# A change to a kernel

A Trainium2 kernel in raw Bass. Each change is traced through the code before it is run; then its result is given, and at the end why.

## The inputs

From the reference program:

~~~python
kernel_name = 'mk_cond_seq_d4_seqx_r4_53c734'
~~~

The reference program's inputs, by name, type and shape:

~~~text
x: float32 [32, 64, 512]
itok_B_17_1546: int32 [32]
itok_B_1_2: int32 [32]
_lenS: int32 [32]
L0_cond_Wq: float32 [512, 512]
L0_cond_Wk: float32 [512, 512]
L0_cond_Wv: float32 [512, 512]
L0_cond_Wp: float32 [512, 512]
L0_cond_bp: float32 [512]
L0_cond_cW1: float32 [512, 2048]
L0_cond_cb1: float32 [2048]
L0_cond_cW2: float32 [2048, 512]
L0_cond_cb2: float32 [512]
L0_cond_mW1: float32 [1024, 2048]
L0_cond_mb1: float32 [2048]
L0_cond_mW2: float32 [2048, 512]
L0_cond_mb2: float32 [512]
L1_cond_W_down: float32 [3, 512, 256]
L1_cond_b_down: float32 [3, 256]
L1_cond_W_up: float32 [3, 256, 512]
L1_cond_b_up: float32 [3, 512]
L1_cond_gamma: float32 [3, 512]
L1_cond_beta: float32 [3, 512]
L2_cond_Wq: float32 [512, 512]
L2_cond_Wk: float32 [512, 512]
L2_cond_Wv: float32 [512, 512]
L2_cond_Wp: float32 [512, 512]
L2_cond_bp: float32 [512]
L2_cond_cW1: float32 [512, 2048]
L2_cond_cb1: float32 [2048]
L2_cond_cW2: float32 [2048, 512]
L2_cond_cb2: float32 [512]
L2_cond_mW1: float32 [1024, 2048]
L2_cond_mb1: float32 [2048]
L2_cond_mW2: float32 [2048, 512]
L2_cond_mb2: float32 [512]
L3_cond_W_down: float32 [3, 512, 256]
L3_cond_b_down: float32 [3, 256]
L3_cond_W_up: float32 [3, 256, 512]
L3_cond_b_up: float32 [3, 512]
L3_cond_ln_w: float32 [3, 512]
L3_cond_ln_b: float32 [3, 512]
~~~

## The kernel

This version passes the check below. Parts that the changes do not touch are left out, as marked.

~~~python
from contextlib import ExitStack
import concourse.bass as bass
from concourse import mybir
F32 = mybir.dt.float32
F32R = mybir.dt.float32r
I32 = mybir.dt.int32
ALU = mybir.AluOpType
ACT = mybir.ActivationFunctionType
AX_X = mybir.AxisListType.X
P = 128
V = 512
KC = V // P
HID = 4 * V
BN = 256
ROLES = 3
BATCHES, SEQ = 32, 64
HALVES = 2
LAYERS = 2
PASSES = HALVES * LAYERS
T = BATCHES * SEQ // HALVES
NB = BATCHES // HALVES
TB = 512
NTB = T // TB
TILES = T // P
TPB = TB // P
GH = 256
MC = GH // P
NG = HID // GH
UNITS = 2 * NG
LOT = ROLES * KC * BN
RP = BN + 3 * V
SCALE = float(V) ** -0.5
EPS = 1e-5
CB1, MB1 = 0, HID // P
BP, CB2, MB2 = 2 * (HID // P), 2 * (HID // P) + KC, 2 * (HID // P) + 2 * KC
NBIAS = 2 * (HID // P) + 3 * KC
HI, LO = 0, 1
PRODUCTS = ((HI, HI), (HI, LO), (LO, HI))
P1, P2, P3, P4, P5, P6, P7 = range(7)
MADE = (P1, P5, P2, P6, P7, P4, P3)
PLACE = {i: n for n, i in enumerate(MADE)}
H00, H11, H10, H01 = range(4)
PLAIN = {(0, 0): P6, (0, 1): P7, (1, 0): P4, (1, 1): P3}
PLAIN_ORDER = (P6, P7, P4, P3)
QUADS = (H00, H10, H01, H11)
STRASSEN = UNITS - 2
BASE, KB = 16512, 1024
def cond_seq_kernel(nc, x_in, fuse_in, c1_in, c2_in, m1_in, m2_in, down_in, up_in, roles_in, bias_in, codes_in, role_in, out):
    with ExitStack() as ctx:
        def at(name, shape, dt, kb):
            return nc.alloc_sbuf_tensor_at(name, shape, dt, offset=BASE + int(kb * KB))
        def sem(name):
            return ctx.enter_context(nc.semaphore(name))
        fused = nc.dram_tensor("fused", (2 * LAYERS, P, 2 * KC * V), F32, kind="Internal").ap()
        xmid = nc.dram_tensor("xmid", (NTB, P, KC, TB), F32, kind="Internal").ap()
        XI, AC, AO, CO, HS, ZT, WT, CT = 0, 16, 32, 88, 144, 160, 168, 204
# ... lines 57 to 94 left out
        bias = at("bias", [P, LAYERS, NBIAS], F32, CT + 0.5)
# ... lines 96 to 103 left out
        stats = at("stats", [P, 2, 6], F32, CT + 2.375)
        mv = at("mv", [P, 2, 2], F32, CT + 2.4375)
# ... lines 106 to 108 left out
        psum = ctx.enter_context(nc.psum_tensor("psum", [P, 8, 512], F32))
# ... lines 110 to 123 left out
        def diagonal(h, c):
            return scores[batch_rows[h], :, c, h * SEQ:(h + 1) * SEQ]
        def a_halves(pair, f):
            return a_bank[pair][f][:, :].rearrange("p (i c q) -> p i c q", i=2, c=2)
        def a_part(b, pair, f):
            return acc[:, f, b * TB + pair * 256:b * TB + (pair + 1) * 256].rearrange("p (i q) -> p i q", i=2)
        def bank_a():
            return ps[0]
        def bank_b():
            return ps[1]
        def bank_c(u):
            return ps[6 + u % 2]
        d_out = ps[2:6]
        d_bank, u_bank, h_bank = [ps[6], ps[7]], [ps[0], ps[1], ps[5]], ps[2]
        back_bank = [ps[3], ps[4]] * (TILES // 2 - 1) + [ps[6], ps[7]]
        consts_in = sem("consts_in")
        x_loaded = [sem(f"x_loaded{b}") for b in range(NTB)]
        chunk_loaded = [sem(f"chunk_loaded{k}") for k in range(KC)]
        fuse_loaded = {n: [sem(f"fuse_loaded{n}_{o}") for o in range(2)] for n in range(1, 2 * LAYERS)}
        fuse_hi, fuse_lo, fuse_mm = sem("fuse_hi"), sem("fuse_lo"), sem("fuse_mm")
        fused_hi, fused_lo = sem("fused_hi"), sem("fused_lo")
        fuse_stored = [sem(f"fuse_stored{w}") for w in range(2)]
        fw_loaded = [sem(f"fw_loaded{w}") for w in range(2)]
        made = sem("made")
        codes_ready, oh_ready = sem("codes_ready"), sem("oh_ready")
        xs_hi, xs_lo = sem("xs_hi"), sem("xs_lo")
        t_done, t_hi, t_lo = sem("t_done"), sem("t_hi"), sem("t_lo")
        v_done, v_hi, v_lo = sem("v_done"), sem("v_hi"), sem("v_lo")
        s_done, s_half, ss_done, mx_done, sm_ready, ex_done = (sem(n) for n in ("s_done", "s_half", "ss_done", "mx_done", "sm_ready", "ex_done"))
        rs_done, ri_done, p_zeroed, p_ready = sem("rs_done"), sem("ri_done"), sem("p_zeroed"), sem("p_ready")
        pt_done, pt_hi, pt_lo = sem("pt_done"), sem("pt_hi"), sem("pt_lo")
        pv_done, a_half, a_sum = sem("pv_done"), sem("a_half"), sem("a_sum")
        op_hi = [sem(f"op_hi{i}") for i in range(7)]
        op_lo = [sem(f"op_lo{i}") for i in range(7)]
        t_made = {i: sem(f"t_made{i}") for i in (P5, P6, P7, P4)}
        x12_hi, x12_lo, x12_used = sem("x12_hi"), sem("x12_lo"), sem("x12_used")
        quad_done = sem("quad_done")
        w1_loaded, w2_loaded, xp_loaded = sem("w1_loaded"), sem("w2_loaded"), sem("xp_loaded")
        s1_made, s2_made, s3_made, s4_made = (sem(f"s{i}_made") for i in (1, 2, 3, 4))
        s_hi = [sem(f"s_hi{i}") for i in range(7)]
        s_lo = [sem(f"s_lo{i}") for i in range(7)]
        d_hi, d_lo = sem("d_hi"), sem("d_lo")
        prod = [sem(f"prod{i}") for i in range(7)]
        p1_copied, u2_done, u3_done = sem("p1_copied"), sem("u2_done"), sem("u3_done")
        z22_done, z21_done, z12_done = sem("z22_done"), sem("z21_done"), sem("z12_done")
        h_hi = [sem(f"h_hi{i}") for i in range(4)]
        h_lo = [sem(f"h_lo{i}") for i in range(4)]
        dn_done, acc_done, xadd_done = sem("dn_done"), sem("acc_done"), sem("xadd_done")
        dw_loaded, dw_hi, dw_lo = sem("dw_loaded"), sem("dw_hi"), sem("dw_lo")
        uw_loaded, uw_hi, uw_lo = sem("uw_loaded"), sem("uw_hi"), sem("uw_lo")
        xz_zeroed, hz_zeroed, xc_done, xz_hi, xz_lo = (sem(n) for n in ("xz_zeroed", "hz_zeroed", "xc_done", "xz_hi", "xz_lo"))
        tr_done, dp_done, hp_done, hg_done = (sem(n) for n in ("tr_done", "dp_done", "hp_done", "hg_done"))
        th_done, hz_hi, hz_lo, up_done, y_done = (sem(n) for n in ("th_done", "hz_hi", "hz_lo", "up_done", "y_done"))
        st_done, ag_done, ve_done, rstd_done = (sem(n) for n in ("st_done", "ag_done", "ve_done", "rstd_done"))
        yn_done, g_done, b_done = sem("yn_done"), sem("g_done"), sem("b_done")
        bd_loaded = [sem(f"bd_loaded{s}") for s in range(2)]
        gb_loaded = [sem(f"gb_loaded{s}") for s in range(2)]
        tb_done, x_back = sem("tb_done"), sem("x_back")
        xm_stored = sem("xm_stored")
        stored = [sem(f"stored{s}") for s in range(4)]
        fuse_raw = [[fraw0[:, o, :] for o in range(2)], [fraw1[:, o, :] for o in range(2)]]
        fuse_parts = [[fpart0[:, o, :, :] for o in range(2)], [fpart1[:, o, :, :] for o in range(2)]]
        fuse_bank = [ps[0:4], ps[4:8]]
        def fuse_n(n):
            return 2 * (KC + n)
        def fused_w(w, part):
            return fw[:, w, part, :].rearrange("p (k n) -> p k n", k=KC)
        def kind_of(u):
            return u // NG
        def w_block(u, m, k):
            return (w1m if kind_of(u) else w1c)[:, 2 * m + k, :]
        def slot(u, i):
            return (wsm if kind_of(u) else wsc)[:, PLACE[i], :, :]
        def plain(u):
            return u % NG == 0
        def units(p, u, i=None):
            if i in PLAIN_ORDER or i is None:
                return UNITS * p + u
            return strassen(p, u)
        def strassen(p, u):
            return STRASSEN * p + u - (u > 0) - (u > NG)
        def quads(p, kind, h):
            return 4 * (2 * p + kind) + QUADS.index(h) + 1
        def w_source(u, i):
            n = 4 * P if kind_of(u) else 2 * P
            if plain(u):
                return {PLAIN[m, k]: w_block(u, m, k) for m in range(2) for k in range(2)}[i]
            return {P1: w_block(u, 0, 0), P5: comb[:, 0:n], P6: comb[:, 0:n], P2: w_block(u, 0, 1),
                    P7: w_block(u, 1, 0), P4: w_block(u, 1, 1), P3: w_block(u, 0, 1)}[i]
        def x_block(k, b):
            return acc[:, 2 * k:2 * k + 2, b * TB:(b + 1) * TB]
        def op_source(kind, i):
            if i in (P1, P2, P3):
                return {P1: x_block(0, 0), P2: x_block(1, 0), P3: x_block(1, 1)}[i]
            return (cop_raw if kind else aop_raw)[:, i, LO, :, :]
        def x12(kind):
            return cop[:, P7 if kind else P4, :, :, :]
        def plain_bank(kind):
            return {H00: ps[0], H10: ps[6], H01: ps[1], H11: ps[7]} if kind else {H00: ps[2], H10: ps[3], H01: ps[4], H11: ps[5]}
        def h_place(h):
            return {H00: (0, 0), H11: (1, 1), H10: (1, 0), H01: (0, 1)}[h]
        def h_source(h, u):
            if plain(u):
                return plain_bank(kind_of(u))[h]
            return {H00: bank_a(), H11: zt[:, 2, :], H10: zt[:, 0, :], H01: zt[:, 1, :]}[h]
        def h_raw(h):
            return zt[:, {H00: 3, H11: 2, H10: 0, H01: 1}[h], :]
        block = ctx.enter_context(nc.Block())
        @block.sync
        def _(sp):
            for k in range(KC):
                for o in range(2):
                    sp.dma_start(fuse_raw[0][o][:, k * V:(k + 1) * V], fuse_in[0, o, :, k * V:(k + 1) * V]).then_inc(chunk_loaded[k], 16)
            for n in range(1, 2 * LAYERS):
                if n >= 2:
                    sp.wait_ge(fuse_lo, fuse_n(n - 2))
                for o in range(2):
                    sp.dma_start(fuse_raw[n % 2][o], fuse_in[n, o]).then_inc(fuse_loaded[n][o], 16)
                if n == 1:
                    sp.dma_start(bias[:, :, :], bias_in).then_inc(consts_in, 16)
                    sp.dma_start(codes_i[:, :], codes_in).then_inc(consts_in, 16)
                    sp.dma_start(roles[:, :], role_in).then_inc(consts_in, 16)
                    for b in range(NTB):
                        sp.dma_start(x[:, :, b * TB:(b + 1) * TB], x_in[0, b]).then_inc(x_loaded[b], 16)
            for n in range(2 * LAYERS):
                sp.wait_ge(fused_lo, KC * (n + 1))
                sp.dma_start(fused[n], fw[:, n % 2, :, :].rearrange("p l n -> p (l n)").bitcast(F32)).then_inc(fuse_stored[n % 2], 16)
            sp.wait_ge(consts_in, 48)
            def load_role(layer, half, i, cols, loaded):
                sp.nop(nofuse=True)
                for b in range(2):
                    r = sp.value_load(roles[0:1, bass.ds(half * NB + 2 * i + b, 1)], min_val=0, max_val=ROLES - 1)
                    sp.dma_start(rolep[i % 2][b * SEQ:(b + 1) * SEQ, cols],
                                 roles_in[layer, bass.ds(r, 1), cols].to_broadcast([SEQ, cols.stop - cols.start])).then_inc(loaded[i % 2], 16)
            def one_pass(half, layer):
                p = 2 * half + layer
                first = UNITS * p
                def load_w1(u):
                    g = u % NG
                    if kind_of(u):
                        sp.dma_start(w1m[:, :, :].rearrange("p b n -> p (b n)"), m1_in[layer, g]).then_inc(w1_loaded, 16)
                    else:
                        sp.dma_start(w1c[:, :, :].rearrange("p b n -> p (b n)"), c1_in[layer, g]).then_inc(w1_loaded, 16)
                def load_w2(u):
                    g = u % NG
                    sp.dma_start(w2[:, :], (m2_in if kind_of(u) else c2_in)[layer, g]).then_inc(w2_loaded, 16)
                def load_bd(i):
                    if i >= 2:
                        sp.wait_ge(hp_done, 8 * p + i - 1)
                    load_role(layer, half, i, slice(0, BN), bd_loaded)
                def load_gb(i):
                    if i >= 2:
                        sp.wait_ge(b_done, 8 * p + i - 1)
                    load_role(layer, half, i, slice(BN, RP), gb_loaded)
                def store(i):
                    if layer == 1:
                        sp.wait_ge(b_done, 8 * p + i + 1)
                        sp.dma_start(out[half * T + i * P:half * T + (i + 1) * P, :], y[i % 4]).then_inc(stored[i % 4], 16)
# ... lines 282 to 334 left out
            for w in range(2):
                sp.wait_ge(fuse_stored[w], 16 * LAYERS)
            for s in range(4):
                sp.wait_ge(stored[s], 16 * HALVES * TILES // 4)
        @block.gpsimd
        def _(pool):
            nc.gpsimd.memset(ident[:, :], 0.0).then_inc(made, 1)
            nc.gpsimd.iota(feat[:, :], [[P, KC]], base=0, channel_multiplier=1,
                           allow_small_or_imprecise_dtypes=True).then_inc(made, 1)
            nc.gpsimd.memset(mhalf[:, :], -0.5).then_inc(made, 1)
            pool.wait_ge(made, 1)
            nc.gpsimd.affine_select(out=ident[:, :], in_=ident[:, :], compare_op=ALU.not_equal, fill=1.0,
                                    base=0, pattern=[[-1, P]], channel_multiplier=1).then_inc(made, 1)
            def combine(p, u):
                n, e = UNITS * p + u, strassen(p, u)
                st = w_source(u, P5)
                pool.wait_ge(w1_loaded, 16 * (n + 1))
                if e:
                    pool.wait_ge(s_lo[P6], n)
                    pool.wait_ge(s4_made, e)
                nc.gpsimd.tensor_tensor(st, w_block(u, 1, 0), w_block(u, 1, 1), ALU.add).then_inc(s1_made, 1)
                pool.wait_ge(s1_made, e + 1)
                nc.gpsimd.tensor_tensor(w_block(u, 1, 0), w_block(u, 0, 0), w_block(u, 1, 0), ALU.subtract).then_inc(s3_made, 1)
                pool.wait_ge(s_lo[P5], e + 1)
                nc.gpsimd.tensor_tensor(st, st, w_block(u, 0, 0), ALU.subtract).then_inc(s2_made, 1)
                pool.wait_ge(s_lo[P2], e + 1)
                pool.wait_ge(s2_made, e + 1)
                nc.gpsimd.tensor_tensor(w_block(u, 0, 1), w_block(u, 0, 1), st, ALU.subtract).then_inc(s4_made, 1)
            for half in range(HALVES):
                for layer in range(LAYERS):
                    p = 2 * half + layer
                    pool.wait_ge(xs_lo, 2 * KC * p + 1)
                    nc.gpsimd.memset(pblk, 0.0).then_inc(p_zeroed, 1)
                    for u in range(UNITS):
                        if not plain(u):
                            combine(p, u)
                    for s in range(2):
                        pool.wait_ge(dn_done, 8 * UNITS * (p + 1) - 4 + 4 * s)
                        nc.gpsimd.memset(xz[:, s, :, :, 1, :].rearrange("p l k t -> p (l k) t").bitcast(F32), 0.0).then_inc(xz_zeroed, 1)
                    for a in (HI, LO):
                        for s in range(2):
                            nc.gpsimd.memset(hz[:, s, a, :, 1, :].bitcast(F32), 0.0).then_inc(hz_zeroed, 1)
                    for i in range(TILES):
                        e, s = 8 * p + i, i % 2
                        pool.wait_ge(ve_done, e + 1)
                        nc.gpsimd.tensor_tensor(rstd[:, s, :], veps[:, s, :], mhalf[:, :], ALU.pow).then_inc(rstd_done, 1)
                        pool.wait_ge(gb_loaded[s], 32 * (4 * p + i // 2 + 1))
                        pool.wait_ge(yn_done, e + 1)
                        nc.gpsimd.tensor_tensor(y[i % 4], y[i % 4], rolep[s][:, BN + V:BN + 2 * V], ALU.mult).then_inc(g_done, 1)
                        pool.wait_ge(g_done, e + 1)
                        nc.gpsimd.tensor_tensor(y[i % 4], y[i % 4], rolep[s][:, BN + 2 * V:BN + 3 * V], ALU.add).then_inc(b_done, 1)
                    if layer == 1:
                        for s in range(4):
                            pool.wait_ge(stored[s], 16 * (TILES // 4) * (half + 1))
        @block.tensor
        def _(pe):
            pe.wait_ge(made, 4)
            def product(out, pairs, start=True, stop=True, reopened=False):
                n, total = 0, 3 * len(pairs)
                for lhs, rhs, wait in pairs:
                    if wait is not None:
                        pe.wait_ge(*wait)
                    for a, b in PRODUCTS:
                        mm = nc.tensor.matmul(out, lhs(a), rhs(b), start=(start and n == 0), stop=(stop and n == total - 1),
                                              skip_group_check=reopened)
                        n += 1
                return mm
            for n in range(20):
                nc.tensor.transpose(ps[7][:, 0:P], ident[:, :], ident[:, :])
            for k in range(KC):
                pe.wait_ge(fuse_lo, 2 * (k + 1))
                u, w = fuse_parts[0]
                for c in range(KC):
                    mm = product(fuse_bank[0][c][:, :], [(lambda a: u[:, a, k * V + c * P:k * V + (c + 1) * P],
                                                          lambda a: w[:, a, k * V:(k + 1) * V], None)], k == 0, k == KC - 1)
                    if k == KC - 1:
                        mm.then_inc(fuse_mm, 1)
            for n in range(1, 2 * LAYERS):
                pe.wait_ge(fuse_lo, fuse_n(n))
                u, w = fuse_parts[n % 2]
                for c in range(KC):
                    if n >= 2:
                        pe.wait_ge(fused_lo, KC * (n - 2) + c + 1)
                    product(fuse_bank[n % 2][c][:, :], [
                        (lambda a, k=k: u[:, a, k * V + c * P:k * V + (c + 1) * P], lambda a, k=k: w[:, a, k * V:(k + 1) * V], None)
                        for k in range(KC)]).then_inc(fuse_mm, 1)
            pe.wait_ge(consts_in, 48)
            def weights_here(p, w):
                if p == 0:
                    pe.wait_ge(fused_lo, KC * (3 + w))
                else:
                    pe.wait_ge(fw_loaded[w], 16 * p)
            def attention(p, half, layer, b):
# ... lines 428 to 430 left out
                for j in range(KC):
# ... lines 432 to 437 left out
                    product(t_bank[j][:, :], [
                        (lambda a, k=k: fused_w(0, a)[:, k, j * P:(j + 1) * P], lambda c, k=k: xs[:, c, k, cols],
                         (xs_lo, 8 * p + KC * b + k + 1) if j == 0 else None) for k in range(KC)]).then_inc(t_done, 1)
                    if b == 0 and layer == 1 and j % 2:
                        turn_back(p - 1, half, TILES - 2 + j // 2)
                if b == 0:
                    pe.wait_ge(t_lo, 8 * p + 1)
                def values(i):
                    if b == 1 and i < 2:
                        pe.wait_ge(a_sum, 16 * p + 4 + i + 1)
                    if i >= 2:
                        pe.wait_ge(v_lo, 8 * p + TPB * b + i - 1)
                    product(v_bank[i % 2][:, :], [
                        (lambda a, k=k: xs[:, a, k, b * TB + i * P:b * TB + (i + 1) * P], lambda c, k=k: fused_w(1, c)[:, k, :], None)
                        for k in range(KC)]).then_inc(v_done, 1)
                def all_scores():
# ... lines 454 to 457 left out
                    for i in range(TPB):
                        out = s_bank[i // 2][:, (i % 2) * 256:(i % 2 + 1) * 256]
                        tile = slice(b * TB + i * P, b * TB + (i + 1) * P)
                        for j in range(KC):
# ... lines 462 to 465 left out
                            mm = nc.tensor.matmul(out[:, 0:P], tq[:, j // 2, LO, j % 2, i * P:(i + 1) * P], xs[:, HI, j, tile],
                                                  start=False, stop=(j == KC - 1))
                    mm.then_inc(s_done, 1)
                values(0)
                all_scores()
# ... lines 471 to 473 left out
                for i in range(TPB):
                    mm = nc.tensor.transpose(pt_bank[:, i * P:(i + 1) * P], pblk[:, i, :], ident[:, :])
                mm.then_inc(pt_done, 1)
                values(3)
                pe.wait_ge(pt_lo, 2 * p + b + 1)
                for pair in range(2):
                    pe.wait_ge(v_lo, 8 * p + TPB * b + 2 * pair + 2)
                    for f in range(KC):
                        for i in range(2 * pair, 2 * pair + 2):
# ... lines 483 to 485 left out
                            mm = nc.tensor.matmul(out[:, 0:P], val[:, LO, v_cols], val[:, HI, p_cols], start=False, stop=True)
                        mm.then_inc(pv_done, 1)
            def block_products(p, u, h, which, last):
                n, kind = UNITS * p + u, kind_of(u)
# ... lines 490 to 510 left out
                def tokens(k):
                    if b == 0:
                        return ops[:, (P1, P2)[k], :, :, :]
                    return ops[:, P3, :, :, :] if k else x12(which)
# ... lines 515 to 559 left out
            def terms(p, u, *which):
                for i in which:
                    if kind_of(u):
                        term(p, u, i, 0, False)
                        term(p, u, i, 1, True)
                    else:
                        term(p, u, i, 0, True)
# ... lines 567 to 600 left out
            def tile_roles(half, i):
                pe.nop(nofuse=True)
                return [pe.value_load(roles[0:1, bass.ds(half * NB + 2 * i + b, 1)], min_val=0, max_val=ROLES - 1)
                        for b in range(2)]
            def front(p, half, i):
# ... lines 606 to 616 left out
                for b in range(2):
                    for k in range(KC):
                        for a, c in PRODUCTS:
# ... lines 620 to 622 left out
                            n += 1
                mm.then_inc(dp_done, 1)
                if i >= 3:
                    pe.wait_ge(y_done, e - 2)
                for k in range(KC):
                    mm = nc.tensor.matmul(u_bank[i % 3][:, k * P:(k + 1) * P], xc[s][:, k, :], ident[:, :], start=(k == 0), stop=False,
                                          is_transpose=True)
                mm.then_inc(tr_done, 1)
                return r
            def turn_h(p, i):
                e, s = 8 * p + i, i % 2
                pe.wait_ge(hg_done, e + 1)
                if i == 0:
                    pe.wait_ge(acc_done, 8 * UNITS * (p + 1))
                else:
                    pe.wait_ge(hz_lo, e)
                for k in range(2):
                    mm = nc.tensor.transpose(h_bank[:, k * P:(k + 1) * P], hg[s][:, k * P:(k + 1) * P], ident[:, :])
                mm.then_inc(th_done, 1)
            def adapter_up(p, i, r):
                e, s = 8 * p + i, i % 2
# ... lines 644 to 648 left out
                for b in range(2):
                    for k in range(2):
                        for a, c in PRODUCTS:
# ... lines 652 to 654 left out
                            n += 1
                mm.then_inc(up_done, 1)
            def turn_back(p, half, i):
                pe.wait_ge(b_done, 8 * p + i + 1)
                if 2 <= i < TILES - 2:
                    pe.wait_ge(x_back, 8 * half + i - 1)
                for k in range(KC):
                    mm = nc.tensor.transpose(back_bank[i][:, k * P:(k + 1) * P], y[i % 4][:, k * P:(k + 1) * P], ident[:, :])
                mm.then_inc(tb_done, 1)
            for half in range(HALVES):
                for layer in range(LAYERS):
# ... lines 666 to 669 left out
                    r = {i: front(p, half, i) for i in range(2)}
                    turn_h(p, 0)
                    for i in range(TILES):
                        if i + 2 < TILES:
                            r[i + 2] = front(p, half, i + 2)
                        if i + 1 < TILES:
                            turn_h(p, i + 1)
                        if layer == 0 and 2 <= i < TILES - 1:
                            turn_back(p, half, i - 2)
                        adapter_up(p, i, r.pop(i))
                    if layer == 0:
                        turn_back(p, half, TILES - 3)
        @block.scalar
        def _(act):
            def operands(n):
                if n == 0:
                    for k in range(KC):
                        act.wait_ge(chunk_loaded[k], 32)
                        for o in range(2):
                            cols = slice(k * V, (k + 1) * V)
                            nc.scalar.activation(fuse_parts[0][o][:, HI, cols], fuse_raw[0][o][:, cols], ACT.Copy).then_inc(fuse_hi, 1)
                    return
                if n >= 2:
                    act.wait_ge(fuse_mm, KC * (n - 1))
                for o in range(2):
                    act.wait_ge(fuse_loaded[n][o], 16)
                    nc.scalar.activation(fuse_parts[n % 2][o][:, HI, :], fuse_raw[n % 2][o], ACT.Copy).then_inc(fuse_hi, 1)
            def results(n):
                for c in range(KC):
                    act.wait_ge(fuse_mm, KC * n + c + 1)
                    if n >= 2 and c == 0:
                        act.wait_ge(fuse_stored[n % 2], 16)
                    nc.scalar.activation(fw[:, n % 2, HI, c * V:(c + 1) * V], fuse_bank[n % 2][c][:, :], ACT.Copy).then_inc(fused_hi, 1)
            def split_block(p, half, layer, b, k):
                if layer == 0:
                    act.wait_ge(x_loaded[b], 16 * (half + 1))
                else:
                    act.wait_ge(x_back, 8 * half + TPB * (b + 1))
                if p == 0:
                    act.wait_ge(fuse_mm, KC * 3)
                cols = slice(b * TB, (b + 1) * TB)
                nc.scalar.activation(xs[:, HI, k, cols], x[:, k, cols], ACT.Copy).then_inc(xs_hi, 1)
            for n in range(3):
                operands(n)
# ... lines 714 to 721 left out
            def back(half, i):
                act.wait_ge(tb_done, 8 * half + i + 1)
                nc.scalar.activation(x[:, :, i * P:(i + 1) * P], back_bank[i][:, :].rearrange("p (k t) -> p k t", k=KC),
                                     ACT.Copy).then_inc(x_back, 1)
            def attention(p, half, layer, b):
                for j in range(KC):
                    act.wait_ge(t_done, 8 * p + KC * b + j + 1)
                    nc.scalar.activation(tq[:, j // 2, HI, j % 2, :], t_bank[j][:, :], ACT.Copy).then_inc(t_hi, 1)
                    if b == 0 and layer == 1 and j % 2:
                        back(half, TILES - 2 + j // 2)
                def values(i):
                    act.wait_ge(v_done, 8 * p + TPB * b + i + 1)
                    if b == 0 and i == 0 and layer == 0 and half:
                        for s in range(4):
                            act.wait_ge(stored[s], 16 * (TILES // 4) * half)
                    nc.scalar.activation(val[:, HI, i * V:(i + 1) * V], v_bank[i % 2][:, :], ACT.Copy).then_inc(v_hi, 1)
                values(0)
                if b == 0:
# ... lines 740 to 742 left out
                for h in range(2):
                    nc.scalar.activation(ex[batch_rows[h], :, :], diagonal(h, 1), ACT.Copy).then_inc(s_half, 1)
                act.wait_ge(sm_ready, 2 * p + b + 1)
                nc.scalar.activation(ex, sm, ACT.Exp, scale=SCALE).then_inc(ex_done, 1)
                values(1)
                values(2)
                act.wait_ge(pt_done, 2 * p + b + 1)
                nc.scalar.activation(val[:, HI, 2048:2560], pt_bank[:, :], ACT.Copy).then_inc(pt_hi, 1)
                values(3)
                for pair in range(2):
                    for f in range(KC):
                        act.wait_ge(pv_done, 16 * p + 8 * b + 4 * pair + f + 1)
                        nc.scalar.activation(a_part(b, pair, f), a_halves(pair, f)[:, :, 1, :], ACT.Identity,
                                             bias=bias[:, layer, BP + f:BP + f + 1]).then_inc(a_half, 1)
            def op_part(p, kind, i):
                if i in (P1, P2, P3):
                    if kind:
                        act.wait_ge(acc_done, 8 * (UNITS * p + NG - 1) + {P1: 2, P2: 4, P3: 8}[i])
                    else:
                        act.wait_ge(a_sum, 16 * p + {P1: 6, P2: 8, P3: 16}[i])
                else:
                    act.wait_ge(t_made[i], 2 * p + kind + 1)
                nc.scalar.activation((cop if kind else aop)[:, i, HI, :, :], op_source(kind, i), ACT.Copy).then_inc(op_hi[i], 1)
            def x12_part(p, kind):
                if kind:
                    act.wait_ge(acc_done, 8 * (UNITS * p + NG - 1) + 6)
                else:
                    act.wait_ge(a_sum, 16 * p + 14)
                nc.scalar.activation(x12(kind)[:, HI, :, :], x_block(0, 1), ACT.Copy).then_inc(x12_hi, 1)
            def weight_part(p, u, i):
                n, e = UNITS * p + u, strassen(p, u)
# ... lines 774 to 784 left out
                elif p:
                    act.wait_ge(up_done, 8 * p)
                nc.scalar.activation(slot(u, i)[:, HI, :], w_source(u, i), ACT.Copy).then_inc(s_hi[i], 1)
            def down_part(p, u):
                n = UNITS * p + u
                act.wait_ge(w2_loaded, 16 * (n + 1))
                if u:
                    act.wait_ge(dn_done, 8 * n)
                nc.scalar.activation(wd[:, HI, :, :].rearrange("p m n -> p (m n)"), w2[:, :], ACT.Copy).then_inc(d_hi, 1)
            def copy_p1(p, u):
                act.wait_ge(prod[P1], strassen(p, u) + 1)
                act.wait_ge(h_lo[H10], UNITS * p + u)
                nc.scalar.activation(zt[:, 0, :], bank_a()[:, :], ACT.Copy).then_inc(p1_copied, 1)
# ... lines 798 to 856 left out
            for half in range(HALVES):
                for layer in range(LAYERS):
# ... lines 859 to 867 left out
                    def split_x(i):
                        e, s = 8 * p + i, i % 2
                        act.wait_ge(xc_done, e + 1)
                        if i < 2:
                            act.wait_ge(dn_done, 8 * UNITS * (p + 1) - 4 + 4 * i)
                        else:
                            act.wait_ge(dp_done, e - 1)
                        nc.scalar.activation(xz[:, s, HI, :, 0:3:2, :], xc[s].rearrange("p k (b t) -> p k b t", b=2),
                                             ACT.Copy).then_inc(xz_hi, 1)
                    def gelu_h(i):
                        act.wait_ge(hp_done, 8 * p + i + 1)
                        nc.scalar.activation(hg[i % 2], hp[i % 2], ACT.Gelu).then_inc(hg_done, 1)
                    def split_h(i):
                        act.wait_ge(th_done, 8 * p + i + 1)
                        if i == 0:
                            act.wait_ge(dn_done, 8 * UNITS * (p + 1))
                        nc.scalar.activation(hz[:, i % 2, HI, :, 0:3:2, :], h_bank[:, 0:BN].rearrange("p (k b t) -> p k b t", k=2, b=2),
                                             ACT.Copy).then_inc(hz_hi, 1)
                    act.wait_ge(dw_loaded, 16 * (p + 1))
                    act.wait_ge(prod[P3], STRASSEN * (p + 1))
                    nc.scalar.activation(wdn[:, HI, :], raw_d[:, :], ACT.Copy).then_inc(dw_hi, 1)
                    split_x(0)
                    split_x(1)
                    act.wait_ge(uw_loaded, 16 * (p + 1))
                    nc.scalar.activation(wup[:, HI, :], raw_u[:, :], ACT.Copy).then_inc(uw_hi, 1)
                    gelu_h(0)
                    split_x(2)
# ... lines 895 to 904 left out
                            back(half, i - 2)
                        if i == TILES - 2:
                            if layer == 0:
                                for k in range(KC):
                                    split_block(p + 1, half, 1, 0, k)
                            elif half < HALVES - 1:
                                for k in range(KC):
                                    split_block(p + 1, half + 1, 0, 0, k)
                    if layer == 0:
                        back(half, TILES - 3)
        @block.vector
        def _(dve):
            def minus(out, a, hi):
                return nc.vector.tensor_tensor(out, a, hi.bitcast(F32), ALU.subtract)
            def operands(n):
                if n == 0:
                    for k in range(KC):
                        for o in range(2):
                            dve.wait_ge(fuse_hi, 2 * k + o + 1)
                            u, cols = fuse_parts[0][o], slice(k * V, (k + 1) * V)
                            minus(u[:, LO, cols], fuse_raw[0][o][:, cols], u[:, HI, cols]).then_inc(fuse_lo, 1)
                    return
                for o in range(2):
                    dve.wait_ge(fuse_hi, fuse_n(n) - 1 + o)
                    u = fuse_parts[n % 2][o]
                    minus(u[:, LO, :], fuse_raw[n % 2][o], u[:, HI, :]).then_inc(fuse_lo, 1)
            def results(n):
                for c in range(KC):
                    dve.wait_ge(fused_hi, KC * n + c + 1)
                    cols = slice(c * V, (c + 1) * V)
                    minus(fw[:, n % 2, LO, cols], fuse_bank[n % 2][c][:, :], fw[:, n % 2, HI, cols]).then_inc(fused_lo, 1)
            operands(0)
            operands(1)
            dve.wait_ge(consts_in, 48)
            nc.vector.tensor_copy(codes[:, :], codes_i[:, :]).then_inc(codes_ready, 1)
            dve.wait_ge(codes_ready, 1)
            dve.wait_ge(made, 4)
            for layer in range(LAYERS):
                for k in range(KC):
                    nc.vector.tensor_scalar(oh[:, layer, k, :], codes[:, :], feat[:, k:k + 1],
                                            bias[:, layer, CB2 + k:CB2 + k + 1], ALU.is_equal, ALU.add).then_inc(oh_ready, 1)
            operands(2)
            results(0)
            operands(3)
            results(1)
            results(2)
            def split_block(p, b, k):
                dve.wait_ge(xs_hi, 8 * p + KC * b + k + 1)
                cols = slice(b * TB, (b + 1) * TB)
                minus(xs[:, LO, k, cols], x[:, k, cols], xs[:, HI, k, cols]).then_inc(xs_lo, 1)
            for k in range(KC):
                split_block(0, 0, k)
            results(3)
            def attention(p, layer, b):
                for j in range(KC):
                    dve.wait_ge(t_hi, 8 * p + KC * b + j + 1)
                    minus(tq[:, j // 2, LO, j % 2, :], t_bank[j][:, :], tq[:, j // 2, HI, j % 2, :]).then_inc(t_lo, 1)
                def values(i):
                    dve.wait_ge(v_hi, 8 * p + TPB * b + i + 1)
                    minus(val[:, LO, i * V:(i + 1) * V], v_bank[i % 2][:, :], val[:, HI, i * V:(i + 1) * V]).then_inc(v_lo, 1)
                values(0)
                if b == 0:
# ... lines 967 to 969 left out
                for h in range(2):
                    dve.wait_ge(s_half, 4 * p + 2 * b + h + 1)
                    nc.vector.tensor_tensor(sm[rows[h], :, :], diagonal(h, 0), ex[rows[h], :, :], ALU.add).then_inc(ss_done, 1)
                dve.wait_ge(ss_done, 4 * p + 2 * b + 2)
                nc.vector.tensor_reduce(mx[:, :], sm, AX_X, ALU.max).then_inc(mx_done, 1)
                dve.wait_ge(mx_done, 2 * p + b + 1)
                nc.vector.tensor_tensor(sm, sm, mx[:, :].unsqueeze(2).to_broadcast([P, TPB, SEQ]), ALU.subtract).then_inc(sm_ready, 1)
                dve.wait_ge(ex_done, 2 * p + b + 1)
                nc.vector.tensor_reduce(rsum[:, :], ex, AX_X, ALU.add).then_inc(rs_done, 1)
                dve.wait_ge(rs_done, 2 * p + b + 1)
                nc.vector.reciprocal(rinv[:, :], rsum[:, :]).then_inc(ri_done, 1)
                dve.wait_ge(ri_done, 2 * p + b + 1)
                dve.wait_ge(p_zeroed, p + 1)
# ... lines 983 to 987 left out
                dve.wait_ge(pt_hi, 2 * p + b + 1)
                minus(val[:, LO, 2048:2560], pt_bank[:, :], val[:, HI, 2048:2560]).then_inc(pt_lo, 1)
                values(3)
                for pair in range(2):
                    for f in range(KC):
                        dve.wait_ge(a_half, 16 * p + 8 * b + 4 * pair + f + 1)
                        nc.vector.tensor_tensor(a_part(b, pair, f), a_halves(pair, f)[:, :, 0, :], a_part(b, pair, f), ALU.add).then_inc(a_sum, 1)
            def difference(p, kind, i):
                if kind:
# ... lines 997 to 1007 left out
                right = {P5: x_block(0, 0), P6: op_source(kind, P5), P7: x_block(0, 1), P4: op_source(kind, P6)}[i]
                nc.vector.tensor_tensor(op_source(kind, i), left, right, ALU.subtract).then_inc(t_made[i], 1)
            def op_part(p, kind, i):
                dve.wait_ge(op_hi[i], 2 * p + kind + 1)
                if i == P5:
                    dve.wait_ge(t_made[P6], 2 * p + kind + 1)
                if i == P6:
                    dve.wait_ge(t_made[P4], 2 * p + kind + 1)
                ops = cop if kind else aop
                minus(ops[:, i, LO, :, :], op_source(kind, i), ops[:, i, HI, :, :]).then_inc(op_lo[i], 1)
            def x12_part(p, kind):
                dve.wait_ge(x12_hi, 2 * p + kind + 1)
                minus(x12(kind)[:, LO, :, :], x_block(0, 1), x12(kind)[:, HI, :, :]).then_inc(x12_lo, 1)
            def weight_part(p, u, i):
                dve.wait_ge(s_hi[i], units(p, u, i) + 1)
                minus(slot(u, i)[:, LO, :], w_source(u, i), slot(u, i)[:, HI, :]).then_inc(s_lo[i], 1)
            def down_part(p, u):
                dve.wait_ge(d_hi, UNITS * p + u + 1)
                minus(wd[:, LO, :, :].rearrange("p m n -> p (m n)"), w2[:, :], wd[:, HI, :, :].rearrange("p m n -> p (m n)")).then_inc(d_lo, 1)
            def hidden(p, u, h):
                m, b = h_place(h)
                dve.wait_ge(h_hi[h], UNITS * p + u + 1)
                minus(hs[:, b, LO, m, :], h_raw(h), hs[:, b, HI, m, :]).then_inc(h_lo[h], 1)
            def make_u2(p, u):
                e = strassen(p, u)
                dve.wait_ge(p1_copied, e + 1)
                dve.wait_ge(prod[P6], e + 1)
                dve.wait_ge(h_lo[H01], UNITS * p + u)
                nc.vector.tensor_tensor(zt[:, 1, :], bank_b()[:, :], zt[:, 0, :], ALU.add).then_inc(u2_done, 1)
            def make_z22(p, u):
                e = strassen(p, u)
                dve.wait_ge(prod[P7], e + 1)
                dve.wait_ge(h_lo[H11], UNITS * p + u)
                nc.vector.tensor_tensor(zt[:, 2, :], bank_b()[:, :], zt[:, 0, :], ALU.add).then_inc(u3_done, 1)
                dve.wait_ge(prod[P5], e + 1)
                dve.wait_ge(u3_done, e + 1)
                nc.vector.tensor_tensor(zt[:, 2, :], bank_c(u)[:, :], zt[:, 2, :], ALU.add).then_inc(z22_done, 1)
            def make_z21(p, u):
                dve.wait_ge(prod[P4], strassen(p, u) + 1)
                nc.vector.tensor_tensor(zt[:, 0, :], bank_b()[:, :], zt[:, 0, :], ALU.add).then_inc(z21_done, 1)
            def make_z12(p, u):
                dve.wait_ge(prod[P3], strassen(p, u) + 1)
                dve.wait_ge(u2_done, strassen(p, u) + 1)
                nc.vector.tensor_tensor(zt[:, 1, :], bank_c(u)[:, :], zt[:, 1, :], ALU.add).then_inc(z12_done, 1)
# ... lines 1052 to 1065 left out
            def add_x(p, layer, u):
                n = NG * p + u - NG
                o, b = (u - NG) % KC, (u - NG) // KC
                dst = acc[:, o, b * TB:(b + 1) * TB]
                dve.wait_ge(xp_loaded, 16 * (n + 1))
                dve.wait_ge(acc_done, 8 * (UNITS * p + u))
                nc.vector.scalar_tensor_tensor(out=dst, in0=dst, scalar=bias[:, layer, MB2 + o:MB2 + o + 1],
                                               in1=xp[:, :], op0=ALU.add, op1=ALU.add).then_inc(xadd_done, 1)
# ... lines 1074 to 1133 left out
            for half in range(HALVES):
                for layer in range(LAYERS):
# ... lines 1136 to 1144 left out
                    def clip(i):
                        if i >= 2:
                            dve.wait_ge(tr_done, 8 * p + i - 1)
                        nc.vector.tensor_scalar(xc[i % 2], acc[:, :, i * P:(i + 1) * P], 0.0, 1.0, ALU.max, ALU.min).then_inc(xc_done, 1)
                    def split_x(i):
                        s = i % 2
                        dve.wait_ge(xz_hi, 8 * p + i + 1)
                        minus(xz[:, s, LO, :, 0:3:2, :], xc[s].rearrange("p k (b t) -> p k b t", b=2), xz[:, s, HI, :, 0:3:2, :]).then_inc(xz_lo, 1)
                    def params(i):
                        return 32 * (4 * p + i // 2 + 1)
                    def h_bias(i):
                        dve.wait_ge(bd_loaded[i % 2], params(i))
                        dve.wait_ge(dp_done, 8 * p + i + 1)
                        if i >= 2:
                            dve.wait_ge(hg_done, 8 * p + i - 1)
                        nc.vector.tensor_tensor(hp[i % 2], d_bank[i % 2][:, 0:BN], rolep[i % 2][:, 0:BN], ALU.add).then_inc(hp_done, 1)
                    def split_h(i):
                        s = i % 2
                        dve.wait_ge(hz_hi, 8 * p + i + 1)
                        minus(hz[:, s, LO, :, 0:3:2, :], h_bank[:, 0:BN].rearrange("p (k b t) -> p k b t", k=2, b=2),
                              hz[:, s, HI, :, 0:3:2, :]).then_inc(hz_lo, 1)
                    def row_stats(i):
                        e, s = 8 * p + i, i % 2
                        dve.wait_ge(gb_loaded[s], params(i))
                        dve.wait_ge(up_done, e + 1)
                        rows = y[i % 4]
                        if i >= 4:
                            if layer == 0:
                                dve.wait_ge(tb_done, 8 * half + i - 3)
                            else:
                                dve.wait_ge(stored[i % 4], 16 * (2 * half + i // 4))
                        nc.vector.tensor_tensor(rows, u_bank[i % 3][:, :], rolep[s][:, BN:BN + V], ALU.add).then_inc(y_done, 1)
                        dve.wait_ge(y_done, e + 1)
                        nc.vector.bn_stats(stats[:, s, :], rows).then_inc(st_done, 1)
                        dve.wait_ge(st_done, e + 1)
                        dve.nop(nofuse=True)
                        nc.vector.bn_aggr(mv[:, s, :], stats[:, s, :]).then_inc(ag_done, 1)
                        dve.wait_ge(ag_done, e + 1)
                        nc.vector.tensor_scalar(veps[:, s, :], mv[:, s, 1:2], EPS, None, ALU.add).then_inc(ve_done, 1)
                    def normalise(i):
                        s = i % 2
                        dve.wait_ge(rstd_done, 8 * p + i + 1)
                        nc.vector.tensor_scalar(y[i % 4], y[i % 4], mv[:, s, 0:1], rstd[:, s, :], ALU.subtract, ALU.mult).then_inc(yn_done, 1)
                    last = UNITS - 1
                    add(p, layer, last, 0, *range(KC))
                    dve.wait_ge(dw_hi, p + 1)
                    minus(wdn[:, LO, :], raw_d[:, :], wdn[:, HI, :]).then_inc(dw_lo, 1)
                    dve.wait_ge(xadd_done, NG * (p + 1))
                    dve.wait_ge(acc_done, 8 * UNITS * (p + 1) - 4)
                    clip(0)
                    split_x(0)
                    clip(1)
                    add(p, layer, last, 1, *range(KC))
# ... lines 1198 to 1204 left out
                    split_h(0)
                    minus(wup[:, LO, LOT // 2:LOT], raw_u[:, LOT // 2:LOT], wup[:, HI, LOT // 2:LOT]).then_inc(uw_lo, 1)
                    for i in range(TILES):
                        if i == TILES - 2:
# ... lines 1209 to 1227 left out
def _chunks(w):
    import numpy as np
    r, n = w.shape
    return np.ascontiguousarray(w.reshape(r // P, P, n).transpose(1, 0, 2).reshape(P, -1))
def kernel(**inputs):
# ... lines 1233 to 1238 left out
    def blocked(w):
        parts = w.shape[0] // V
        w = w.reshape(parts, 2, 2, P, NG, MC, P)
        return np.ascontiguousarray(w.transpose(4, 3, 5, 1, 0, 2, 6).reshape(NG, P, -1))
    def grouped(w):
        return np.stack([_chunks(w[g * GH:(g + 1) * GH]) for g in range(NG)])
    def columns(b):
        return b.reshape(-1, P).T
# ... lines 1247 to 1264 left out
    args = [nc.dram_tensor(n, v.shape, mybir.dt.from_np(v.dtype), kind="ExternalInput").ap() for n, v in arrays.items()]
    args.append(nc.dram_tensor("out", (BATCHES * SEQ, V), F32, kind="ExternalOutput").ap())
# ... lines 1267 to 1270 left out
~~~

## The check

Each version is built for the chip and then run in the instruction-level simulator with its race detector on. The run must end, and the outputs must be finite and agree with the reference within bounds. A version can fail by a data race, a semaphore race, a deadlock, NaN or inf, wrong values, a read of memory that it has not written, or a refusal by the build. The simulator fills memory that was never written with NaN and refuses most reads of bytes that still belong to an earlier tile. The race detector takes semaphore waits and drains, with what follows from them, as order. Queue order serves between TensorE's matmuls and transposes, except in the row-tile case below; on another engine it does not order a compute instruction's write after an earlier compute instruction's read, whatever the distance. It also counts as data races, when nothing orders them, two engines on one PSUM bank and 32-partition quadrant, reads included; two matmuls from different row tiles of one tiling mode into one bank and quadrant; and two Pool instructions in which different Q7 cores both read or both write the same 16 partitions, the cores being counted from each operand's start partition. A wait on an engine's compute instruction covers its earlier compute instructions. Most reads of SBUF or PSUM bytes last written under another tensor's name are refused, padding included.

## Change 1, to the kernel above

~~~diff
--- before.py
+++ after.py
@@ -138,14 +138,14 @@
         back_bank = [ps[3], ps[4]] * (TILES // 2 - 1) + [ps[6], ps[7]]
         consts_in = sem("consts_in")
         x_loaded = [sem(f"x_loaded{b}") for b in range(NTB)]
-        chunk_loaded = [sem(f"chunk_loaded{k}") for k in range(KC)]
-        fuse_loaded = {n: [sem(f"fuse_loaded{n}_{o}") for o in range(2)] for n in range(1, 2 * LAYERS)}
+        chunk_loaded = [[sem(f"chunk_loaded{n}_{k}") for k in range(KC)] for n in range(2)]
+        fuse_loaded = {n: [sem(f"fuse_loaded{n}_{o}") for o in range(2)] for n in range(2, 2 * LAYERS)}
         fuse_hi, fuse_lo, fuse_mm = sem("fuse_hi"), sem("fuse_lo"), sem("fuse_mm")
         fused_hi, fused_lo = sem("fused_hi"), sem("fused_lo")
         fuse_stored = [sem(f"fuse_stored{w}") for w in range(2)]
         fw_loaded = [sem(f"fw_loaded{w}") for w in range(2)]
         made = sem("made")
-        codes_ready, oh_ready = sem("codes_ready"), sem("oh_ready")
+        codes_ready = sem("codes_ready")
         xs_hi, xs_lo = sem("xs_hi"), sem("xs_lo")
         t_done, t_hi, t_lo = sem("t_done"), sem("t_hi"), sem("t_lo")
         v_done, v_hi, v_lo = sem("v_done"), sem("v_hi"), sem("v_lo")
@@ -174,7 +174,7 @@
         xz_zeroed, hz_zeroed, xc_done, xz_hi, xz_lo = (sem(n) for n in ("xz_zeroed", "hz_zeroed", "xc_done", "xz_hi", "xz_lo"))
         tr_done, dp_done, hp_done, hg_done = (sem(n) for n in ("tr_done", "dp_done", "hp_done", "hg_done"))
         th_done, hz_hi, hz_lo, up_done, y_done = (sem(n) for n in ("th_done", "hz_hi", "hz_lo", "up_done", "y_done"))
-        st_done, ag_done, ve_done, rstd_done = (sem(n) for n in ("st_done", "ag_done", "ve_done", "rstd_done"))
+        st_done, ve_done, rstd_done = (sem(n) for n in ("st_done", "ve_done", "rstd_done"))
         yn_done, g_done, b_done = sem("yn_done"), sem("g_done"), sem("b_done")
         bd_loaded = [sem(f"bd_loaded{s}") for s in range(2)]
         gb_loaded = [sem(f"gb_loaded{s}") for s in range(2)]
@@ -185,7 +185,7 @@
         fuse_parts = [[fpart0[:, o, :, :] for o in range(2)], [fpart1[:, o, :, :] for o in range(2)]]
         fuse_bank = [ps[0:4], ps[4:8]]
         def fuse_n(n):
-            return 2 * (KC + n)
+            return 2 * KC * (n + 1) if n < 2 else 4 * KC + 2 * (n - 1)
         def fused_w(w, part):
             return fw[:, w, part, :].rearrange("p (k n) -> p k n", k=KC)
         def kind_of(u):
@@ -231,14 +231,16 @@
         block = ctx.enter_context(nc.Block())
         @block.sync
         def _(sp):
-            for k in range(KC):
-                for o in range(2):
-                    sp.dma_start(fuse_raw[0][o][:, k * V:(k + 1) * V], fuse_in[0, o, :, k * V:(k + 1) * V]).then_inc(chunk_loaded[k], 16)
+            for n in range(2):
+                for k in range(KC):
+                    for o in range(2):
+                        cols = slice(k * V, (k + 1) * V)
+                        sp.dma_start(fuse_raw[n][o][:, cols], fuse_in[n, o, :, cols]).then_inc(chunk_loaded[n][k], 16)
             for n in range(1, 2 * LAYERS):
                 if n >= 2:
                     sp.wait_ge(fuse_lo, fuse_n(n - 2))
-                for o in range(2):
-                    sp.dma_start(fuse_raw[n % 2][o], fuse_in[n, o]).then_inc(fuse_loaded[n][o], 16)
+                    for o in range(2):
+                        sp.dma_start(fuse_raw[n % 2][o], fuse_in[n, o]).then_inc(fuse_loaded[n][o], 16)
                 if n == 1:
                     sp.dma_start(bias[:, :, :], bias_in).then_inc(consts_in, 16)
                     sp.dma_start(codes_i[:, :], codes_in).then_inc(consts_in, 16)
@@ -401,15 +403,16 @@
                 return mm
             for n in range(20):
                 nc.tensor.transpose(ps[7][:, 0:P], ident[:, :], ident[:, :])
-            for k in range(KC):
-                pe.wait_ge(fuse_lo, 2 * (k + 1))
-                u, w = fuse_parts[0]
-                for c in range(KC):
-                    mm = product(fuse_bank[0][c][:, :], [(lambda a: u[:, a, k * V + c * P:k * V + (c + 1) * P],
-                                                          lambda a: w[:, a, k * V:(k + 1) * V], None)], k == 0, k == KC - 1)
-                    if k == KC - 1:
-                        mm.then_inc(fuse_mm, 1)
-            for n in range(1, 2 * LAYERS):
+            for n in range(2):
+                u, w = fuse_parts[n]
+                for k in range(KC):
+                    pe.wait_ge(fuse_lo, 2 * KC * n + 2 * (k + 1))
+                    for c in range(KC):
+                        mm = product(fuse_bank[n][c][:, :], [(lambda a: u[:, a, k * V + c * P:k * V + (c + 1) * P],
+                                                              lambda a: w[:, a, k * V:(k + 1) * V], None)], k == 0, k == KC - 1)
+                        if k == KC - 1:
+                            mm.then_inc(fuse_mm, 1)
+            for n in range(2, 2 * LAYERS):
                 pe.wait_ge(fuse_lo, fuse_n(n))
                 u, w = fuse_parts[n % 2]
                 for c in range(KC):
@@ -682,15 +685,14 @@
         @block.scalar
         def _(act):
             def operands(n):
-                if n == 0:
+                if n < 2:
                     for k in range(KC):
-                        act.wait_ge(chunk_loaded[k], 32)
+                        act.wait_ge(chunk_loaded[n][k], 32)
                         for o in range(2):
                             cols = slice(k * V, (k + 1) * V)
-                            nc.scalar.activation(fuse_parts[0][o][:, HI, cols], fuse_raw[0][o][:, cols], ACT.Copy).then_inc(fuse_hi, 1)
+                            nc.scalar.activation(fuse_parts[n][o][:, HI, cols], fuse_raw[n][o][:, cols], ACT.Copy).then_inc(fuse_hi, 1)
                     return
-                if n >= 2:
-                    act.wait_ge(fuse_mm, KC * (n - 1))
+                act.wait_ge(fuse_mm, KC * (n - 1))
                 for o in range(2):
                     act.wait_ge(fuse_loaded[n][o], 16)
                     nc.scalar.activation(fuse_parts[n % 2][o][:, HI, :], fuse_raw[n % 2][o], ACT.Copy).then_inc(fuse_hi, 1)
@@ -917,12 +919,12 @@
             def minus(out, a, hi):
                 return nc.vector.tensor_tensor(out, a, hi.bitcast(F32), ALU.subtract)
             def operands(n):
-                if n == 0:
+                if n < 2:
                     for k in range(KC):
                         for o in range(2):
-                            dve.wait_ge(fuse_hi, 2 * k + o + 1)
-                            u, cols = fuse_parts[0][o], slice(k * V, (k + 1) * V)
-                            minus(u[:, LO, cols], fuse_raw[0][o][:, cols], u[:, HI, cols]).then_inc(fuse_lo, 1)
+                            dve.wait_ge(fuse_hi, 2 * KC * n + 2 * k + o + 1)
+                            u, cols = fuse_parts[n][o], slice(k * V, (k + 1) * V)
+                            minus(u[:, LO, cols], fuse_raw[n][o][:, cols], u[:, HI, cols]).then_inc(fuse_lo, 1)
                     return
                 for o in range(2):
                     dve.wait_ge(fuse_hi, fuse_n(n) - 1 + o)
@@ -942,7 +944,7 @@
             for layer in range(LAYERS):
                 for k in range(KC):
                     nc.vector.tensor_scalar(oh[:, layer, k, :], codes[:, :], feat[:, k:k + 1],
-                                            bias[:, layer, CB2 + k:CB2 + k + 1], ALU.is_equal, ALU.add).then_inc(oh_ready, 1)
+                                            bias[:, layer, CB2 + k:CB2 + k + 1], ALU.is_equal, ALU.add)
             operands(2)
             results(0)
             operands(3)
@@ -1176,10 +1178,10 @@
                         nc.vector.tensor_tensor(rows, u_bank[i % 3][:, :], rolep[s][:, BN:BN + V], ALU.add).then_inc(y_done, 1)
                         dve.wait_ge(y_done, e + 1)
                         nc.vector.bn_stats(stats[:, s, :], rows).then_inc(st_done, 1)
-                        dve.wait_ge(st_done, e + 1)
+                        dve.wait_ge(st_done, 2 * e + 1)
                         dve.nop(nofuse=True)
-                        nc.vector.bn_aggr(mv[:, s, :], stats[:, s, :]).then_inc(ag_done, 1)
-                        dve.wait_ge(ag_done, e + 1)
+                        nc.vector.bn_aggr(mv[:, s, :], stats[:, s, :]).then_inc(st_done, 1)
+                        dve.wait_ge(st_done, 2 * e + 2)
                         nc.vector.tensor_scalar(veps[:, s, :], mv[:, s, 1:2], EPS, None, ALU.add).then_inc(ve_done, 1)
                     def normalise(i):
                         s = i % 2
~~~

### Trace

1. The diff, in order.
   - `chunk_loaded` becomes two lists of four semaphores. `fuse_loaded` loses n = 1.
   - `oh_ready` and `ag_done` are removed.
   - `fuse_n` gets new totals.
   - SP loads `fuse_raw[1]` in column chunks, and the whole-buffer loads move under `n >= 2`.
   - PE runs n = 1 chunk by chunk into `fuse_bank[1]` = `ps[4:8]`.
   - ACT and DVE `operands(1)` are chunked over `fuse_parts[1]`.
   - The one-hot `tensor_scalar` writes lose their increment.
   - `bn_aggr` increments `st_done`, whose waits become 2e+1 and 2e+2.

2. Semaphore count. `chunk_loaded` goes from 4 to 8, `fuse_loaded` from 6 to 4, and two single semaphores go. That is +4 −2 −2 = 0, so the total is unchanged and the semaphore budget is no new concern. No SBUF or PSUM tensor changes size.

3. Totals of `fuse_n`. With KC = 4 the formula gives n=0: 8, n=1: 16, n=2: 16+2 = 18, n=3: 16+4 = 20. DVE increments `fuse_lo` 8 times for n=0, 8 for n=1, and 2 each for n=2 and n=3, reaching 8, 16, 18, 20. ACT increments `fuse_hi` in the same pattern. The old values 8, 10, 12, 14 matched the old pattern, so the change in the constants follows the change in the counts.

4. SP nesting. The first loop issues 16 DMAs. For n=0 and n=1 each (n, k) semaphore gets two increments of 16, hence 32. In the second loop n=1 skips both the wait and the loads, then still issues bias, codes, roles and x. n=2 waits `fuse_lo >= 8` and n=3 waits `fuse_lo >= 16`, then each loads two halves. Could the n=3 load land on `fuse_raw[1]` while chunk 3 is being read? The 16th `fuse_lo` comes from the DVE subtract of k=3, o=1. That subtract follows the ACT copy through `fuse_hi >= 16`, so every reader of the buffer has finished. For n=2 the value 8 covers raw 0 likewise.

5. Chunk addresses. `fuse_raw[1][o][:, k*512:(k+1)*512]` is filled from `fuse_in[1, o, :, cols]`, with four chunks covering 2048 columns. ACT waits `chunk_loaded[1][k] >= 32` before copying either half. Two DMAs share that semaphore, but 32 is their full sum. The Trainium skill's DMA page says only the full count means that all data landed. No partial value is waited on, so sharing does no harm here.

6. DVE chunk waits for n=1: `2*KC*n + 2*k + o + 1`. First trip: 8+0+0+1 = 9. Middle, k=2, o=0: 13. Last, k=3, o=1: 16. ACT writes k-major then o, so increment 9 is exactly (k=0, o=0) of n=1 and 16 is the last. Each read of the HI part and of raw is matched. For n=2, `fuse_n(2) - 1 + o` gives 17 and 18; for n=3, 19 and 20. All reachable and exact.

7. PE waits. For n=1 they are 8 + 2(k+1) = 10, 12, 14, 16, so at k both u and w chunks have their LO part, and HI was produced before it. The left operand is `k*V + c*P`, 128 columns inside chunk k; the right is chunk k. No column of a later chunk is touched. The lambdas use the current k, c, u and w and are called inside `product` before the loop moves on, so late binding does not bite.

8. PSUM state at n=1. Four groups are open together. Does one group's first matmul clear another's written bits? Each c has its own bank, `ps[4]` to `ps[7]`, and the Trainium skill's PSUM page limits a clear to the bank holding the output. Start is true only at k=0, first product. Stop is set only at k=3, last product. Twelve products per bank are summed, as the old form did. `ps[7]` held the warm-up transposes, which are earlier TensorE work, and the start flag overwrites them.

9. `fuse_mm` counts. n=0 adds 4 at k=3 and n=1 adds 4 at k=3, in order c. For results(1) ACT waits `4 + c + 1`: value 5 means bank `ps[4]` is complete, 8 means `ps[7]` is complete. For n=2 PE still waits `fused_lo >= c + 1` before reusing `ps[c]`. The totals after n=1 are 8 as before, so `fuse_mm >= KC*3` in `split_block` keeps its meaning.

10. Reuse of `fuse_parts`. ACT operands(2) overwrites parts 0 HI after `fuse_mm >= 4`, reached by the last matmul of n=0. It also waits `fuse_loaded[2]`, whose DMA followed `fuse_lo >= 8`, so DVE reads of HI are ordered too. DVE writes LO after `fuse_hi >= 17`, which carries that `fuse_mm` wait. operands(3) needs `fuse_mm >= 8` and the load behind `fuse_lo >= 16`. Closed in both buffers.

11. Is there a cycle in the start-up? PE n=1 needs only ACT and DVE operands(1), which need only the chunk loads. ACT operands(2) needs PE n=0 and SP's n=2 load, which needs DVE operands(0). DVE between operands(1) and (2) needs `consts_in` (issued before SP's first blocking wait) and `made`. No ring appears.

12. `oh_ready`. No printed line waits on it. The reader of `oh` lies in unprinted lines, possibly in `add`; an unseen wait would be an undefined name, but nothing printed shows one. Does dropping the increment expose the read? Later DVE instructions carry increments, such as `fused_lo`, and a wait on those covers earlier DVE work. DVE also waits for its own `ss_done` and `mx_done` in attention before any MLP. The write of `oh` is thereby ordered for a later reader, even on the same engine where the Trainium skill's VectorE page warns of stale reads.

13. `st_done`. With e = 8p+i: before tile e the value is 2e. `bn_stats` makes it 2e+1, the wait asks 2e+1, `bn_aggr` makes 2e+2, the wait asks 2e+2. First tile: 1, 2. Tile e=13: 27, 28. Last e=31: 63, 64. Could the aggregate's increment meet the first wait? It is issued only after that wait has passed, so each value has one source. The `veps` read of `mv` keeps its order. `normalise` reads `mv` after `rstd_done`, which follows `ve_done`, which follows the wait at 2e+2. Rewriting `stats[:, s, :]` two tiles later follows that same wait.

14. Other uses of `fuse_lo`, `fuse_n` or `ag_done` in omitted lines cannot be examined; printed ones agree.

15. Weighing. Every changed count lands on its exact producer, and the removed increments have no printed waiter. The riskiest new access is PE reading chunk k of `fuse_parts[1]` while later chunks are still being written; `pe.wait_ge(fuse_lo, 2 * KC * n + 2 * (k + 1))` closes it. The forecast is that it passes, with small residual doubt about hidden lines.

Verdict before the run: it passes the check (chance of passing: 92 in 100).

### Result

The version passed the check.

## Why change 1 passed

A near version failed with a semaphore race:

~~~text
SemaphoreRace: Activation (I-20251) waits for semaphore $103 chunk_loaded0 >= 32, which can be met by SP (I-104) (incremented it to 16), SP (I-105) (incremented it to 32) and also by SP (I-105) (incremented it to 32), SP (I-112) (incremented it to 48): on hardware the wait may pass after either.
~~~

From that version to this one (the hunks that bear on the fault; 4 others are left out):

~~~diff
--- before.py
+++ after.py
@@ -139,5 +139,5 @@
         consts_in = sem("consts_in")
         x_loaded = [sem(f"x_loaded{b}") for b in range(NTB)]
-        chunk_loaded = [sem(f"chunk_loaded{k}") for k in range(KC)]
+        chunk_loaded = [[sem(f"chunk_loaded{n}_{k}") for k in range(KC)] for n in range(2)]
         fuse_loaded = {n: [sem(f"fuse_loaded{n}_{o}") for o in range(2)] for n in range(2, 2 * LAYERS)}
         fuse_hi, fuse_lo, fuse_mm = sem("fuse_hi"), sem("fuse_lo"), sem("fuse_mm")
@@ -236,5 +236,5 @@
                     for o in range(2):
                         cols = slice(k * V, (k + 1) * V)
-                        sp.dma_start(fuse_raw[n][o][:, cols], fuse_in[n, o, :, cols]).then_inc(chunk_loaded[k], 16)
+                        sp.dma_start(fuse_raw[n][o][:, cols], fuse_in[n, o, :, cols]).then_inc(chunk_loaded[n][k], 16)
             for n in range(1, 2 * LAYERS):
                 if n >= 2:
@@ -688,5 +688,5 @@
                 if n < 2:
                     for k in range(KC):
-                        act.wait_ge(chunk_loaded[k], 32 * (n + 1))
+                        act.wait_ge(chunk_loaded[n][k], 32)
                         for o in range(2):
                             cols = slice(k * V, (k + 1) * V)
~~~

The easiest place to break is the start-up load. SP issues all sixteen chunk DMAs without a wait between them, so chunk k of pair 0 and chunk k of pair 1 can be in flight together.

The line that keeps it right is `chunk_loaded = [[sem(f"chunk_loaded{n}_{k}") ...` with `.then_inc(chunk_loaded[n][k], 16)` and `act.wait_ge(chunk_loaded[n][k], 32)`. Each semaphore gets exactly two increments of 16, so 32 can only mean that both halves of that chunk have landed.

The near version used `chunk_loaded[k]` for both n and waited `32 * (n + 1)`. Its message names `chunk_loaded0 >= 32`: I-104 and I-105 are its first two loads, and I-112 is a third that raises it to 48. I-112 is likely the o = 0 load of chunk 0 for n = 1. With three DMAs unordered, 32 may be reached while one n = 0 half is still missing.

The message gives the rule that one set of unordered increments must not be able to meet a wait in place of another set. The Trainium skill's DMA page gives the chip side: DMAs in flight that share one semaphore can fill each other's count. The first wait of the kernel before the change, `act.wait_ge(chunk_loaded[k], 32)`, was safe because only n = 0 incremented that semaphore.

The trace in hindsight. The forecast was right. Steps 4 and 5 decided it: "each (n, k) semaphore gets two increments of 16, hence 32", and 32 is the full sum. Step 15 named the PE read of `fuse_parts[1]` as riskiest; the near run points instead at the load semaphores, which steps 4 and 5 had already closed. Step 12 guessed that `add` reads `oh` and rested on left-out lines; the pass settles, for the simulator, that no hidden wait on `oh_ready` and no unordered read of `oh` remains. Step 14's doubt about hidden uses of `fuse_lo`, `fuse_n` or `ag_done` is settled in the same way. The `st_done` counts of step 13, 2e+1 and 2e+2 up to 63 and 64, stand.

To carry over. When a chunked load is extended to a second buffer and nothing orders the two sets of DMAs, check that each wait's semaphore receives only the increments that the wait's value sums, instead of scaling the threshold on a shared one.
